# A change to a kernel

A Trainium2 kernel in raw Bass. Each change is traced through the code before it is run; then its result is given, and at the end why.

## The inputs

From the reference program:

~~~python
kernel_name = 'mk_prb_d1_jaxref_r8_0198f3'
~~~

The reference program's inputs, by name, type and shape:

~~~text
L0_attn_x: float32 [8, 512, 128]
L0_attn_Wq: float32 [128, 128]
L0_attn_bq: float32 [128]
L0_attn_Wk: float32 [128, 128]
L0_attn_bk: float32 [128]
L0_attn_Wv: float32 [128, 128]
L0_attn_bv: float32 [128]
L0_attn_Wo: float32 [128, 128]
L0_attn_bo: float32 [128]
L0_attn_attn_scale: float32 [1]
L0_ffn_Wr: float32 [128, 8]
L0_ffn_W1: float32 [8, 128, 512]
L0_ffn_b1: float32 [8, 512]
L0_ffn_W2: float32 [8, 512, 128]
L0_ffn_b2: float32 [8, 128]
L0_ffn_fw1: float32 [128, 512]
L0_ffn_fb1: float32 [512]
L0_ffn_fw2: float32 [512, 128]
L0_ffn_fb2: float32 [128]
~~~

## The kernel

This version passes the check below. Parts that the changes do not touch are left out, as marked.

~~~python
from contextlib import ExitStack
import concourse.bass as bass
from concourse import mybir
ALU = mybir.AluOpType
ACT = mybir.ActivationFunctionType
AX = mybir.AxisListType
F32 = mybir.dt.float32
BF16 = mybir.dt.bfloat16
I32 = mybir.dt.int32
P = 128
B, T = 8, 512
TOK = B * T
TPB = T // P
NT = TOK // P
H, D = 16, 8
G = 4
W = 32
CHUNK = 64
F = 512
FC = F // P
E, TOPK = 8, 2
CAP = max(int(1.25 * (1024 * TOPK / E)), 4)
# ... lines 23 to 27 left out
FAR = 1.0e6
# ... lines 29 to 34 left out
class Count:
    def __init__(self, sem, base=0):
        self.sem, self.base, self.n = sem, base, 0
    def inc(self, ins):
        self.n += 1
        ins.then_inc(self.sem, 1)
        return ins
    def wait(self, eng):
        eng.wait_ge(self.sem, self.base + self.n)
def moe_attention_kernel(nc, x, Wq, bq, Wk, bk, Wv, bv, Wo, bo, attn_scale,
# ... lines 45 to 47 left out
    xnT_d = nc.dram_tensor("xnT_d", (P, TOK), F32, kind="Internal").ap()
# ... lines 49 to 54 left out
    with ctx:
        def sb(name, shape, dt=F32, c=ctx):
            return c.enter_context(nc.sbuf_tensor(name, shape, dt))
        def banks(name, n, c, dt=F32):
            return c.enter_context(nc.psum_tensor(name, [P, n, 512], dt))
        def sem(name):
            return ctx.enter_context(nc.semaphore(name))
        s_pass = sem("waits_passed")
        x_all = sb("x_all", [P, NT, P])
        yfb_all = sb("yfb_all", [P, NT, P])
# ... lines 65 to 67 left out
        BC = [("b2", E * P), ("fb2", P), ("bv", P), ("bo", P)]
# ... lines 69 to 75 left out
        NBR = E * FC + FC + 2
        bT = sb("bT", [P, NBR])
        idx = sb("idx", [P, TOPK, NT], I32)
        wgt = sb("wgt", [P, TOPK + 1, NT])
        qT = sb("qT", [P, 2, H, T], BF16)
        kT = sb("kT", [P, 2, H, T], BF16)
        v_s = sb("v_s", [P, 2, TPB, H, W])
        g1 = sb("g1", [P, 2, TOPK, TPB, P])
# ... lines 84 to 102 stand in the diff
        rstd = sb("rstd", [P, NT], c=c1)
        mhalf = sb("mhalf", [P, NT], c=c1)
        qs = sb("qs", [P, 2, T], c=c1)
# ... lines 106 to 130 stand in the diff
        s_wl = sem("weights_loaded")
        s_rows = sem("rows_loaded")
        s_scl = sem("scale_loaded")
        s_bcr = sem("broadcast_rows_loaded")
        s_const = sem("consts_ready")
# ... lines 136 to 142 left out
        a_ld = [sem(f"qkx_loaded{i}") for i in range(2)]
# ... lines 144 to 161 left out
        s_xl = [sem(f"xnT_loaded{i}") for i in range(2)]
# ... lines 163 to 166 left out
        s_g = sem("gelu_done")
        s_y = sem("yfb_in_psum")
        s_yc = sem("yfb_copied")
        s_z = sem("shifted_logits")
        s_e = sem("exp_logits")
# ... lines 172 to 177 stand in the diff
        s_xtc = sem("xgT_ready")
        s_h2 = sem("expert_h_in_psum")
        s_g2 = sem("expert_gelu_done")
        s_y2 = sem("expert_y_in_psum")
        s_y2c = sem("expert_y_ready")
        s_yst = sem("expert_y_stores_done")
# ... lines 184 to 189 stand in the diff
                    r = 32 * a + D * c
                    sp.dma_start(qT[r:r + D, slot, :, :],
                                 qp_d[a].rearrange("(h d) t -> d h t", d=D)[:, :, bass.ds(nb * T, T)]).then_inc(sem, 16)
                    sp.dma_start(kT[r:r + D, slot, :, :],
                                 kp_d[c].rearrange("(h d) t -> d h t", d=D)[:, :, bass.ds(nb * T, T)]).then_inc(sem, 16)
# ... lines 195 to 202 stand in the diff
            def _(sp):
                sp.sem_inc(s_st[0], 1)
                sp.sem_inc(s_st[1], 1)
                sp.sem_inc(s_xst[0], 1)
                sp.sem_inc(s_xst[1], 1)
                for c in range(4):
                    t0 = c * NT // 4
                    sp.dma_start(x_all[:, t0:t0 + NT // 4, :],
                                 x_rows[t0 * P:(t0 + NT // 4) * P, :].rearrange("(n p) c -> p n c", p=P)).then_inc(s_x[c], 16)
                    if c == 0:
                        for n, w in enumerate((Wq, Wk, Wv, Wo)):
                            sp.dma_start(wn[:, n, :], w).then_inc(s_wn, 16)
                        sp.dma_start(brows[0:E * FC, :], b1.rearrange("e (c p) -> (e c) p", p=P)).then_inc(s_rows, 16)
                        sp.dma_start(brows[FB1C:FB1C + FC, :], fb1.rearrange("(c p) -> c p", p=P)).then_inc(s_rows, 16)
                        sp.dma_start(brows[BQC:BQC + 1, :], bq.rearrange("(a p) -> a p", a=1)).then_inc(s_rows, 16)
                        sp.dma_start(brows[BKC:BKC + 1, :], bk.rearrange("(a p) -> a p", a=1)).then_inc(s_rows, 16)
                        sp.dma_start(scale_s[:, :],
                                     attn_scale.rearrange("(a p) -> a p", a=1).to_broadcast([P, 1])).then_inc(s_scl, 16)
                        sp.dma_start(wr_s[:, :], Wr).then_inc(s_wl, 16)
                sp.dma_start(bc[:, 0:E * P],
                             b2.rearrange("(a e) p -> a (e p)", a=1).to_broadcast([P, E * P])).then_inc(s_bcr, 16)
                for name, v in (("fb2", fb2), ("bv", bv), ("bo", bo)):
                    sp.dma_start(bc[:, bc_at[name]:bc_at[name] + P],
                                 v.rearrange("(a p) -> a p", a=1).to_broadcast([P, P])).then_inc(s_bcr, 16)
                sp.dma_start(fw1_s[:, :], fw1).then_inc(b_w, 16)
# ... lines 228 to 240 left out
                for k in range(2):
                    sp.dma_start(kT[QROWS:SROWS, k, :, :].rearrange("p h (a t) -> p (h a) t", t=P),
                                 ones_bf[0:2, :].unsqueeze(1).to_broadcast([2, H * T // P, P])).then_inc(s_clq, 16)
                with sp.Fori(0, B // 2) as i:
                    for k in range(2):
# ... lines 246 to 248 left out
                        sp.dma_start(xnT_d[:, bass.ds(n * T, T)], xnT[:, k, :]).then_inc(s_xst[k], 16)
# ... lines 250 to 252 left out
                        sp.sem_inc(s_pass, 1)
                        for m, d in enumerate((qp_d, kp_d)):
                            sp.dma_start(d.rearrange("j p t -> p j t")[:, :, bass.ds(n * T, T)],
                                         parts[:, k, m, :, :]).then_inc(s_st[k], 16)
                for k in range(2):
# ... lines 258 to 269 stand in the diff
                ch = Count(s_c0)
                pool.sem_inc(s_xnc, 1)
                ch.inc(pool.memset(ident[:, :], 0.0))
                ch.inc(pool.memset(after_bf[:, :], 0.0))
                ch.inc(pool.memset(keep_min[:, :], HUGE))
                pool.memset(g1[:, :, :, :, :], 0.0).then_inc(s_zero, 1)
                pool.memset(ones_bf[:, :], 1.0).then_inc(s_const, 1)
                pool.memset(ones_nt[:, :], 1.0).then_inc(s_const, 1)
                ch.wait(pool)
                pool.affine_select(out=ident[:, :], in_=ident[:, :], compare_op=ALU.not_equal, fill=1.0,
                                   base=0, pattern=[[-1, P]], channel_multiplier=1).then_inc(s_const, 1)
                pool.affine_select(out=after_bf[:, :], in_=after_bf[:, :], compare_op=ALU.is_ge, fill=-1.0,
                                   base=0, pattern=[[1, P]], channel_multiplier=-1).then_inc(s_const, 1)
                for lo, base, step, channel, fill in ((CHUNK, -CHUNK, 0, 1, 0.0), (CHUNK, CHUNK, 1, -1, 0.0),
                                                      (0, 0, 1, -1, 0.0), (0, CHUNK - 1, 0, -1, HUGE)):
                    half = keep_min[:, lo:lo + CHUNK]
                    ch.inc(pool.affine_select(out=half, in_=half, compare_op=ALU.is_ge, fill=fill, base=base,
                                              pattern=[[step, CHUNK]], channel_multiplier=channel))
                    ch.wait(pool)
                for e in range(E):
                    ins = pool.memset(w8[:, e:e + 1], float(E - e))
                ins.then_inc(s_const, 1)
                ch.inc(pool.memset(mhalf[:, :], -0.5))
                ch.wait(pool)
# ... lines 294 to 297 left out
                def keep(i, k):
                    n = 2 * i + k
                    pool.wait_ge(s_xn, n + 1)
                    pool.tensor_copy(xn_all[:, bass.ds(n * TPB, TPB), :], xn_s[:, k, :, :]).then_inc(s_xnc, 1)
# ... lines 302 to 313 left out
                ch.wait(pool)
                pool.affine_select(out=ident_bf[:, :], in_=ident_bf[:, :], compare_op=ALU.not_equal, fill=1.0,
                                   base=0, pattern=[[-1, P]], channel_multiplier=1).then_inc(b_c, 1)
                for lo, base, step, channel, fill in ((0, 0, -1, 1, MASKED), (0, CHUNK - 1, 0, -1, MASKED),
# ... lines 318 to 321 left out
                    ch.wait(pool)
# ... lines 323 to 328 left out
            def _(dve):
# ... lines 330 to 333 left out
                def layer_norm(n, k, ch):
# ... lines 335 to 337 left out
                    for j in range(TPB):
                        ins = dve.tensor_scalar(xn_s[:, k, j, :],
# ... lines 340 to 345 left out
                    ch.wait(dve)
                    dve.sem_inc(s_xn, 1)
                def statistics(c):
                    tiles = range(c * NT // 4, (c + 1) * NT // 4)
                    dve.wait_ge(s_x[c], 16)
                    for t in tiles:
                        ins = dve.bn_stats(stats[:, t, :], x_all[:, t, :])
                    ins.then_inc(s_bs, 1)
                    dve.wait_ge(s_bs, 3 * c + 1)
                    for t in tiles:
                        ins = dve.bn_aggr(mv[:, t, :], stats[:, t, :])
                    ins.then_inc(s_bs, 1)
                    dve.wait_ge(s_bs, 3 * c + 2)
                    dve.tensor_scalar(vare[:, tiles[0]:tiles[-1] + 1], mv[:, tiles[0]:tiles[-1] + 1, 1], EPS, None,
                                      ALU.add).then_inc(s_bs, 1)
                def batch(i, k, ch, last=False):
                    n = 2 * i + k
                    for m, col in ((0, BQC), (1, BKC)):
                        dve.wait_ge(s_qk, 2 * n + m + 1)
                        if m == 0:
                            dve.tensor_scalar(qs[:, m, :], pq[:, m, :], bT[:, col:col + 1], scale_s[:, :],
                                              ALU.add, ALU.mult).then_inc(s_qs, 1)
                        else:
                            dve.tensor_scalar(qs[:, m, :], pq[:, m, :], bT[:, col:col + 1], None,
                                              ALU.add).then_inc(s_qs, 1)
# ... lines 371 to 378 left out
                    dve.tensor_copy(logits[:, bass.ds(n * TPB, TPB), :],
                                    pl[:, 0, 0:TPB * E].rearrange("p (j e) -> p j e", e=E)).then_inc(s_lc, 1)
# ... lines 381 to 386 left out
                def fallback_out(f):
                    dve.wait_ge(s_y, f + 1)
                    dve.tensor_tensor(yfb_all[:, bass.ds((2 * f + 1) * TPB, TPB), :],
                                      py[:, 0, :].rearrange("p (j c) -> p j c", c=P),
                                      bcast("fb2").unsqueeze(1).to_broadcast([P, TPB, P]), ALU.add).then_inc(s_yc, 1)
                PER = 2 * TPB
                ch = Count(s_dv)
# ... lines 394 to 396 left out
                assert ch.n == PER // 2
# ... lines 398 to 400 left out
                batch(0, 0, Count(s_dv, PER // 2))
# ... lines 402 to 404 left out
                with dve.Fori(0, B // 2 - 1) as i:
                    cl = Count(s_dv, PER + i * PER)
                    batch(i, 1, cl)
                    batch(i, 2, cl)
                    assert cl.n == PER
                batch(B // 2 - 1, 1, None, last=True)
# ... lines 411 to 481 stand in the diff
                act.activation(wT[:, :, :], pq[:, 0, :].rearrange("p (w c) -> p w c", c=P), ACT.Copy).then_inc(s_wtc, 1)
                act.wait_ge(s_wt, 2)
                act.activation(bT[:, :], pl[:, 0, 0:NBR], ACT.Copy).then_inc(s_wtc, 1)
                act.sem_inc(s_g, 1)
# ... lines 486 to 489 left out
                def gelus(i, k, chunks):
                    for c in chunks if k == 1 else ():
                        act.wait_ge(s_h, FC * i + c + 1)
                        act.activation(hfb[:, c, :], ph[:, c % 2, :], ACT.Gelu,
                                       bias=bT[:, FB1C + c:FB1C + c + 1]).then_inc(s_g, 1)
# ... lines 495 to 514 left out
                act.activation(pr[:, :, :], tmp[:, :, :], ACT.Exp).then_inc(s_e, 1)
            @block.tensor
            def _(pe):
# ... lines 518 to 524 left out
                pe.transpose(pl[:, 0, 0:NBR], brows[:, :], ident[0:NBR, 0:NBR]).then_inc(s_wt, 1)
                def fb_first(f, chunks):
                    for c in chunks:
                        if c >= 2:
                            pe.wait_ge(s_g, FC * f + c)
                        pe.matmul(ph[:, c % 2, :], fw1_s[:, c * P:(c + 1) * P], xnT[:, 1, :],
                                  start=True, stop=True).then_inc(s_h, 1)
                def fb_second(f, tiles):
                    if 0 in tiles:
                        pe.wait_ge(s_g, FC * f + FC + 1)
                        pe.wait_ge(s_yc, f + 1)
                    for t in tiles:
                        for c in range(FC):
                            mm = pe.matmul(py[:, 0, t * P:(t + 1) * P], hfb[:, c, t * P:(t + 1) * P],
                                           fw2_s[:, c, :], start=(c == 0), stop=(c == FC - 1))
                    if TPB - 1 in tiles:
                        mm.then_inc(s_y, 1)
# ... lines 542 to 546 left out
                def batch(i, k, last=False):
# ... lines 548 to 553 left out
                    for j in range(TPB):
                        mm = pe.matmul(pl[:, 0, j * E:(j + 1) * E], xnT[:, k % 2, j * P:(j + 1) * P], wr_s[:, :],
                                       start=True, stop=True)
                    mm.then_inc(s_lg, 1)
                    if k == 1:
                        fb_first(i, (0, 1))
                    elif k == 2:
                        fb_second(i, (0, 1))
                    if not last:
                        transpose_xn(n + 1, k + 1)
                    if k == 1:
                        fb_first(i, (2, 3))
                    elif k == 2:
                        fb_second(i, (2, 3))
                transpose_xn(0, 0)
                pe.wait_ge(s_wl, 16)
                pe.wait_ge(s_wtc, 2)
                batch(0, 0)
                pe.wait_ge(b_w, 32)
                with pe.Fori(0, B // 2 - 1) as i:
                    for k in (1, 2):
# ... lines 575 to 591 stand in the diff
        hT = sb("hT", [P, 2, FC, CAP], c=cm)
# ... lines 593 to 599 stand in the diff
        cp = sb("cp", [P, 2, 8, P], BF16, c=cm)
        half = sb("half", [P, 2, HS, 8, P // 2], BF16, c=cm)
        quarter = sb("quarter", [P, HS, 8, P // 4], BF16, c=cm)
        eighth = sb("eighth", [P, HS, 8, P // 8], BF16, c=cm)
        negm = sb("negm", [P, H, TPB], c=cm)
        shift = sb("shift", [P, 2, H, TPB], BF16, c=cm)
        shT = sb("shT", [P, 2, P], BF16, c=cm)
        pm = banks("pm", 6, cm)
# ... lines 608 to 613 stand in the diff
        b_m = sem("b_block_maxima")
        b_cp = sem("b_odd_slot_copied")
        b_h = sem("b_odd_slot_halved")
        b_q = sem("b_odd_maxima_steps")
        b_n = sem("b_negated_maxima")
        b_hi = sem("b_shift_high")
        b_sh = sem("b_shift_ready")
        b_t = sem("b_shift_in_psum")
        b_tc = sem("b_shiftT_ready")
        b_st = [sem(f"b_shift_stored{i}") for i in range(2)]
        def slot_pieces(s):
            out, at = [], 0
            for h in range(H):
                for qt in range(TPB):
                    done, n = 0, TPB - qt
                    while done < n:
                        g = at // 8
                        m = min(n - done, 4 - at % 4)
                        if g == s:
                            out.append((h, qt, qt + done, m, at % 8))
                        at += m
                        done += m
            return out
        with cm, nc.Block() as block:
            @block.sync
            def _(sp):
                def next_qk(p, k):
                    sp.wait_ge(b_s, p * NS + NS)
                    sp.sem_inc(s_pass, 1)
                    load_qk(sp, B - 2 - p + 2 * k, k, b_ld[k])
                HB = B // 4
                with sp.Fori(1, HB) as i:
                    for k in range(2):
# ... lines 647 to 653 stand in the diff
                        next_qk(B // 2 + 2 * i + k, k)
                        for j in range(2):
                            e = 2 * (2 * i + k) + j
                            sp.wait_ge(s_y2, e + 1)
                            sp.sem_inc(s_pass, 1)
                            sp.dma_start(w1_s[:, j, :], W1.rearrange("e d f -> (e d) f")[bass.ds(e * P, P), :]).then_inc(s_we[j], 16)
                            sp.dma_start(w2_s[:, j, :, :],
                                         W2.rearrange("e f d -> (e f) d")[bass.ds(e * F, F), :].rearrange("(c p) n -> p c n", p=P)).then_inc(s_we[j], 16)
                            sp.dma_start(xg_s[:, j, 0:2, :],
                                         xg_d[bass.ds(e * CAP, 2 * P), :].rearrange("(s p) c -> p s c", p=P)).then_inc(s_we[j], 16)
                            sp.dma_start(xg_s[0:CAP - 2 * P, j, 2, :],
                                         xg_d[bass.ds(e * CAP + 2 * P, CAP - 2 * P), :]).then_inc(s_we[j], 16)
                sp.wait_ge(b_st[1], 16 * (B // 2) + 1)
                load_shifts(sp, 0, 0)
            @block.gpsimd
            def _(pool):
                pool.sem_inc(s_yst, 2)
# ... lines 671 to 676 stand in the diff
                            out=xg_d[:, :], out_offset=bass.IndirectOffsetOnAxis(ap=idx[:, a, t:t + 1], axis=0),
                            in_=xn_all[:, t, :], in_offset=None,
                            bounds_check=SLOTS - 1, oob_is_err=False).then_inc(s_sc, 16)
                with pool.Fori(0, E // 2) as i:
                    for k in range(2):
                        e = 2 * i + k
                        pool.wait_ge(s_y2c, e + 2)
                        pool.dma_start(y_d[bass.ds(e * CAP, 2 * P), :].rearrange("(s p) c -> p s c", p=P),
                                       y_s[:, k, 0:2, :]).then_inc(s_ys[k], 16)
                        pool.dma_start(y_d[bass.ds(e * CAP + 2 * P, CAP - 2 * P), :],
                                       y_s[0:CAP - 2 * P, k, 2, :]).then_inc(s_ys[k], 16)
# ... lines 688 to 690 left out
            def _(dve):
# ... lines 692 to 696 left out
                def odd_maxima(n, k, h, step):
                    dve.wait_ge(b_q, 3 * (2 * n + h) + step + 4)
                    if step == 0:
# ... lines 700 to 705 left out
                    else:
                        odd = blkmax[:, k, :].rearrange("p (t o b) -> p t o b", o=2, b=8)[:, HS * h:HS * (h + 1), 1, :]
                        dve.tensor_reduce(odd, eighth[:, :, :, :], AX.X, ALU.max).then_inc(b_q, 1)
# ... lines 709 to 712 left out
                def row_maxima(n, k):
                    dve.wait_ge(b_q, 6 * n + 4)
                    dve.wait_ge(b_m, n * (NS // 2) + 2)
                    dve.wait_ge(b_sh, n + 1)
                    v, at = blkmax[:, 1 - k, :].rearrange("p (h b) -> p h b", h=H), 0
                    for qt in range(TPB):
                        ins = dve.tensor_reduce(negm[:, :, qt], v[:, :, at:at + TPB - qt], AX.X, ALU.max, negate=True)
                        at += TPB - qt
                        ins.then_inc(b_n, 1)
# ... lines 722 to 737 left out
                def maxima(n, k, extra):
                    for s in range(NS):
                        if s % 2 == 0:
                            dve.wait_ge(b_s, 2 * NS + n * NS + s + 1)
                            dve.tensor_reduce(blkmax[:, k, s * 8:s * 8 + 8],
                                              pm[:, slot_bank(s):slot_bank(s) + 2, :].rearrange("p a (b c) -> p (a b) c", c=P),
                                              AX.X, ALU.max).then_inc(b_m, 1)
                            if s >= 2:
                                halve(n, s // 2 - 1)
                            finish(n, k, s)
                        if s in (12, 14, 16):
                            odd_maxima(n, k, 0, (s - 12) // 2)
                        if s in extra:
                            extra[s]()
                def expert_out(e, j):
                    dve.wait_ge(s_y2, e + 3)
                    dve.wait_ge(s_yst, e + 1)
                    dve.tensor_tensor(y_s[:, j, 0:2, :], py[:, 0, 0:2 * P].rearrange("p (s c) -> p s c", c=P),
                                      bc[:, bass.ds(e * P, P)].unsqueeze(1).to_broadcast([P, 2, P]), ALU.add)
                    dve.tensor_tensor(y_s[0:CAP - 2 * P, j, 2, :], py[0:CAP - 2 * P, 0, 2 * P:3 * P],
                                      bc[0:CAP - 2 * P, bass.ds(e * P, P)], ALU.add).then_inc(s_y2c, 1)
                def fallback_out(n):
                    dve.wait_ge(s_y, B // 2 + n + 1)
# ... lines 761 to 767 stand in the diff
                with dve.Fori(0, B // 4) as i:
                    for k in range(2):
                        n = 2 * i + k
                        maxima(B // 2 + n, k, {9: lambda: expert_out(2 * n, 0),
                                               19: lambda: expert_out(2 * n + 1, 1)})
# ... lines 773 to 775 left out
            def _(act):
# ... lines 777 to 781 left out
                def shift_rows(n, k, i):
# ... lines 783 to 785 left out
                    act.dma_start(sh_d.rearrange("b r t -> (b r) t")[bass.ds((B + 1 - n - 2 * k) * P, P), :], shT[:, k, :]).then_inc(b_st[k], 16)
                def copy_odd(n, s):
                    act.wait_ge(b_s, 2 * NS + n * NS + s + 1)
# ... lines 789 to 791 left out
                def gelu(e, j, c):
                    act.wait_ge(s_h2, FC * e + c + 1)
                    act.activation(hT[:, j, c, :], ph[:, c % 2, 0:CAP], ACT.Gelu,
                                   bias=bT[:, bass.ds(B1C + e * FC + c, 1)]).then_inc(s_g2, 1)
                with act.Fori(0, B // 4) as i:
                    for k in range(2):
                        n = 2 * i + k
                        for s in range(1, NS, 2):
                            copy_odd(n, s)
                            if s in FB1:
                                c = FB1.index(s)
                                act.wait_ge(s_h, FC * (B // 2 + n) + c + 1)
                                act.activation(hf[:, c, :], ph[:, c % 2, :], ACT.Gelu,
                                               bias=bT[:, FB1C + c:FB1C + c + 1]).then_inc(s_g, 1)
# ... lines 806 to 827 left out
            def _(pe):
                pe.sem_inc(b_s, 2 * NS)
# ... lines 830 to 832 left out
                def scores(n, k, s):
                    pe.wait_ge(b_cp if s % 2 else b_m, n * (NS // 2) + s // 2 + 1)
# ... lines 835 to 841 left out
                    for h, qt, kt, m, at in slot_pieces(s):
                        bank, c0 = slot_bank(s) + at // 4, (at % 4) * P
# ... lines 844 to 852 left out
                def batch_maxima(n, k, i, between):
                    pe.wait_ge(b_ld[k], 16 * 18 * (i + 1))
                    for s in range(NS):
                        scores(n, k, s)
                        for piece in between.get(s, ()):
                            piece()
                        if s == TS:
                            transpose_shifts(n)
                def fb_first(n, k, i, c):
                    if c == 0:
                        pe.wait_ge(s_xl[k], 16 * i + 16)
                        pe.wait_ge(s_yc, B // 2 + n + 1)
                    elif c == 1:
# ... lines 866 to 872 stand in the diff
                        pe.wait_ge(s_g, FC * (B // 2 + n) + FC + h)
                    for c in range(FC // 2 * h, FC // 2 * (h + 1)):
                        mm = pe.matmul(py[:, 0, t * P:(t + 1) * P], hf[:, c, t * P:(t + 1) * P],
                                       fw2_s[:, c, :], start=(c == 0), stop=(c == FC - 1))
                    if t == TPB - 1 and h == 1:
                        mm.then_inc(s_y, 1)
                def ex_turn(e, j, n):
                    pe.wait_ge(s_we[j], 64 * n + 64)
                    pe.wait_ge(s_g2, FC * e + 1)
                    pe.wait_ge(b_tc, B // 2 + n + 1)
                    for s, (s0, rows) in enumerate(ST):
                        mm = pe.transpose(p_turn[:, s0:s0 + rows], xg_s[0:rows, j, s, :], ident[0:rows, 0:rows])
                    mm.then_inc(s_xt, 1)
                def ex_first(e, j, c):
# ... lines 887 to 890 left out
                    elif c >= 2:
                        pe.wait_ge(s_g2, FC * e + c)
                    pe.matmul(ph[:, c % 2, 0:CAP], w1_s[:, j, c * P:(c + 1) * P], xgT[:, j, :],
                              start=True, stop=True).then_inc(s_h2, 1)
                def ex_second(e, j, s, h):
                    if s == 0:
                        pe.wait_ge(s_g2, FC * e + FC + h)
                    s0, n = ST[s]
                    for c in range(FC // 2 * h, FC // 2 * (h + 1)):
                        mm = pe.matmul(py[0:n, 0, s * P:(s + 1) * P], hT[:, j, c, s0:s0 + n],
# ... lines 901 to 916 stand in the diff
                        between = {}
                        for j in range(2):
                            e, o = 2 * n + j, EX0[j]
                            between.setdefault(o, []).append(lambda e=e, j=j: ex_turn(e, j, n))
                            for c in range(FC):
                                between.setdefault(o + 1 + c, []).append(lambda e=e, j=j, c=c: ex_first(e, j, c))
                            for s in range(len(ST)):
                                for h in range(2):
                                    at = min(o + 5 + 2 * s + h, o + 9)
                                    between.setdefault(at, []).append(lambda e=e, j=j, s=s, h=h: ex_second(e, j, s, h))
                        between.setdefault(TS, []).append(lambda: pe.wait_ge(s_g2, FC * (2 * n + 2) + 1))
                        batch_maxima(B // 2 + n, k, i + B // 4, between)
                transpose_shifts(B)
        c12.close()
        c2 = ExitStack()
        pb = sb("pb", [P, RING, UNIT], c=c2)
        o_raw = sb("o_raw", [P, 2, T], c=c2)
        rd = sb("rd", [P, 2, TPB, G], c=c2)
        oq = sb("oq", [P, 2, TPB, H, D], c=c2)
        oT = sb("oT", [P, T], c=c2)
# ... lines 937 to 979 left out
        with c2, nc.Block() as block:
            @block.sync
            def _(sp):
                sp.wait_ge(b_st[0], 16 * (B // 2) + 17)
                load_shifts(sp, 1, 1)
                with sp.Fori(1, B // 2) as i:
                    for k in range(2):
# ... lines 987 to 993 left out
                        sp.dma_start(xT2[:, k, :], xnT_d[:, bass.ds(n * T, T)]).then_inc(a_ld[k], 16)
            @block.gpsimd
            def _(pool):
                pool.sem_inc(a_ost, 2)
                STEPS = 8
                def rest(i, k):
# ... lines 1000 to 1002 left out
                    def step(ins):
                        ch.inc(ins)
                        ch.wait(pool)
# ... lines 1006 to 1056 left out
            def _(dve):
# ... lines 1058 to 1061 left out
                def new_v(n, k):
                    dve.wait_ge(a_v, n + 3)
                    dve.tensor_tensor(v_s[:, k % 2, :, :, 0:D],
                                      pv[:, 0, :].rearrange("p (j h d) -> p j h d", h=H, d=D),
                                      bcast("bv").rearrange("p (h d) -> p h d", d=D).unsqueeze(1).to_broadcast([P, TPB, H, D]),
                                      ALU.add).then_inc(a_vc, 1)
# ... lines 1068 to 1084 left out
                def normalise(gg, k, g):
# ... lines 1086 to 1088 left out
                    dve.reciprocal(rd[:, g % 2, :, :], o4[:, :, :, D]).then_inc(a_rd, 1)
                    dve.wait_ge(a_rd, gg + 1)
                    for j in range(TPB):
                        ins = dve.tensor_tensor(oq[:, k % 2, j, g * G:(g + 1) * G, :], o4[:, j, :, 0:D],
                                                rd[:, g % 2, j, :].unsqueeze(2).to_broadcast([P, G, D]), ALU.mult)
                    ins.then_inc(a_oq, 1)
# ... lines 1095 to 1097 left out
                def result(n, k):
# ... lines 1099 to 1101 left out
                    dve.tensor_tensor(res[:, k % 2, :, :], pv[:, 0, :].rearrange("p (j c) -> p j c", c=P),
                                      acc[:, k % 2, :, :], ALU.add).then_inc(a_res, 1)
# ... lines 1104 to 1131 left out
            def _(pe):
# ... lines 1133 to 1187 left out
                def group(i, k, g, behind=NGR):
                    before = (i, k - (g == 0), (g - 1) % NGR)
                    if g == 0:
                        pe.wait_ge(a_ld[k % 2], 16 * 20 * (i + k // 2) + 32)
# ... lines 1192 to 1222 left out
def kernel(**inputs):
# ... lines 1224 to 1229 left out
    for name in _INS:
        a = _np.ascontiguousarray(inputs[name])
        arrays[f"in_{name}_dram"] = a
        args.append(nc.dram_tensor(f"in_{name}_dram", a.shape, _mybir.dt.from_np(a.dtype), kind="ExternalInput").ap())
    for i, (shape, dtype) in enumerate(_OUTS):
        dt = _mybir.dt.from_np(_np.dtype(dtype))
        args.append(nc.dram_tensor(f"out_{i}_dram", shape, dt, kind="ExternalOutput").ap())
# ... lines 1237 to 1239 left out
~~~

## The check

Each version is built for the chip and then run in the instruction-level simulator with its race detector on. The run must end, and the outputs must be finite and agree with the reference within bounds. A version can fail by a data race, a semaphore race, a deadlock, NaN or inf, wrong values, a read of memory that it has not written, or a refusal by the build. The simulator fills memory that was never written with NaN and refuses most reads of bytes that still belong to an earlier tile.

## Change 1, to the kernel above

~~~diff
--- before.py
+++ after.py
@@ -84,19 +84,32 @@
         xT2 = sb("xT2", [P, 2, T])
         c12 = ctx.enter_context(ExitStack())
         xn_all = sb("xn_all", [P, NT, P], c=c12)
-        xT1 = sb("xT1", [P, 2, T], c=c12)
         fw1_s = sb("fw1_s", [P, F], c=c12)
         fw2_s = sb("fw2_s", [P, FC, P], c=c12)
         hide = sb("hide", [P, P], BF16, c=c12)
         ident_bf = sb("ident_bf", [P, P], BF16, c=c12)
+        route = sb("route", [P, 3, NT * E], c=c12)
+        logits, pr, tmp = (route[:, j, :].rearrange("p (n e) -> p n e", e=E) for j in range(3))
+        ones_bf = sb("ones_bf", [P, P], BF16, c=c12)
+        after_bf = sb("after_bf", [P, P], BF16, c=c12)
+        tmp2 = sb("tmp2", [P, NT, E], c=c12)
+        m1 = sb("m1", [P, NT, E], c=c12)
+        m2 = sb("m2", [P, NT, E], c=c12)
+        assign = sb("assign", [P, NT, E], c=c12)
+        slotk = sb("slotk", [P, NT, E], c=c12)
+        w8 = sb("w8", [P, E], c=c12)
+        rsm = sb("rsm", [P, 8, NT], c=c12)
+        elig = sb("elig", [P, 2, NT], BF16, c=c12)
+        escan = sb("escan", [P, 2, NT], BF16, c=c12)
+        ones_nt = sb("ones_nt", [P, NT], c=c12)
+        ovf = sb("ovf", [P, NT], c=c12)
+        mx, sm, p1, p2, fb, fbn, t1, t2 = (rsm[:, j, :] for j in range(8))
         c1 = ExitStack()
         hfb = sb("hfb", [P, FC, T], c=c1)
         xn_s = sb("xn_s", [P, 2, TPB, P], c=c1)
         xnT = sb("xnT", [P, 2, T], c=c1)
         wr_s = sb("wr_s", [P, E], c=c1)
         brows = sb("brows", [NBR, P], c=c1)
-        ones_bf = sb("ones_bf", [P, P], BF16, c=c1)
-        after_bf = sb("after_bf", [P, P], BF16, c=c1)
         stats = sb("stats", [P, NT, 6], c=c1)
         mv = sb("mv", [P, NT, 2], c=c1)
         vare = sb("vare", [P, NT], c=c1)
@@ -106,25 +119,10 @@
         rem = sb("rem", [P, 2, T], c=c1)
         wn = rem[:, 0, :].rearrange("p (w c) -> p w c", w=4)
         parts = sb("parts", [P, 2, 2, NPARTS, T], BF16, c=c1)
-        logits = sb("logits", [P, NT, E], c=c1)
-        pr = sb("pr", [P, NT, E], c=c1)
-        tmp = sb("tmp", [P, NT, E], c=c1)
-        tmp2 = sb("tmp2", [P, NT, E], c=c1)
-        m1 = sb("m1", [P, NT, E], c=c1)
-        m2 = sb("m2", [P, NT, E], c=c1)
-        assign = sb("assign", [P, NT, E], c=c1)
-        slotk = sb("slotk", [P, NT, E], c=c1)
-        w8 = sb("w8", [P, E], c=c1)
-        rsm = sb("rsm", [P, 8, NT], c=c1)
-        elig = sb("elig", [P, 2, NT], BF16, c=c1)
-        escan = sb("escan", [P, 2, NT], BF16, c=c1)
-        ones_nt = sb("ones_nt", [P, NT], c=c1)
-        ovf = sb("ovf", [P, NT], c=c1)
         pt = banks("pt", 1, c1)
         pq = banks("pq", 2, c1)
         pl = banks("pl", 1, c1)
         ph = banks("ph", 2, c1)
-        pw = banks("pw", 1, c1)
         py = banks("py", 1, c1)
         s_x = [sem(f"x_loaded{i}") for i in range(4)]
         s_wn = sem("wn_loaded")
@@ -172,6 +170,8 @@
         s_el = sem("eligible_ready")
         s_rk = sem("rank_in_psum")
         s_ix = sem("slots_ready")
+        s_rc = sem("routing_chain")
+        s_rr = sem("ranks_read")
         s_sc = sem("rows_scattered")
         s_we = [sem(f"expert_loaded{i}") for i in range(2)]
         s_xt = sem("xgT_in_psum")
@@ -184,6 +184,8 @@
         s_ys = [sem(f"expert_y_stored{i}") for i in range(2)]
         def bcast(name, n=P):
             return bc[:, bc_at[name]:bc_at[name] + n]
+        def bc8(a):
+            return a.unsqueeze(2).to_broadcast([P, NT, E])
         def load_qk(sp, nb, slot, sem):
             for a in range(NPARTS):
                 for c in range(NPARTS):
@@ -195,8 +197,6 @@
         def load_shifts(sp, n, k):
             sp.dma_start(qT[QROWS:SROWS, k, :, :],
                          sh_d.rearrange("b (a r) t -> (b a) (r t)", a=2)[bass.ds(2 * n, 2), :].rearrange("a (h t) -> a h t", h=H)).then_inc(a_ld[k], 16)
-        def rank_bank(e):
-            return (pl if e % 2 else pw)[:, 0, 0:NT]
         B1C, FB1C, BQC, BKC = 0, E * FC, E * FC + FC, E * FC + FC + 1
         with c1, nc.Block() as block:
             @block.sync
@@ -258,12 +258,10 @@
                     sp.wait_ge(s_st[k], 32 * (B // 2) + 1)
                     sp.wait_ge(s_xst[k], 16 * (B // 2) + 1)
                 for j in range(2):
-                    sp.dma_start(xT1[:, j, :], xnT_d[:, 2 * j * T:(2 * j + 1) * T]).then_inc(s_xl[j], 16)
+                    sp.dma_start(xT2[:, j, :], xnT_d[:, 2 * j * T:(2 * j + 1) * T]).then_inc(s_xl[j], 16)
                 sp.wait_ge(s_clq, 16 * (2 * NPARTS * 2 + 2))
                 for slot in range(2):
                     load_qk(sp, B - 2 + slot, slot, b_ld[slot])
-                for k in range(2):
-                    sp.dma_start(xT2[:, k, :], xnT_d[:, k * T:(k + 1) * T]).then_inc(a_ld[k], 16)
                 sp.wait_ge(s_xgz, 32)
             @block.gpsimd
             def _(pool):
@@ -411,71 +409,11 @@
                 ch = Count(s_dv, PER * (B // 2))
                 dve.wait_ge(s_lc, B + 1)
                 dve.wait_ge(s_const, 5)
-                def bc8(a):
-                    return a.unsqueeze(2).to_broadcast([P, NT, E])
-                mx, sm, p1, p2, fb, fbn, t1, t2 = (rsm[:, j, :] for j in range(8))
-                w8b = w8[:, :].unsqueeze(1).to_broadcast([P, NT, E])
-                def step(ins):
-                    ch.inc(ins)
-                    ch.wait(dve)
-                ch.inc(dve.memset(fb, 0.0))
-                step(dve.tensor_reduce(mx, logits[:, :, :], AX.X, ALU.max))
+                dve.memset(fb, 0.0)
+                ch.inc(dve.tensor_reduce(mx, logits[:, :, :], AX.X, ALU.max))
+                ch.wait(dve)
                 dve.tensor_tensor(tmp[:, :, :], logits[:, :, :], bc8(mx), ALU.subtract).then_inc(s_z, 1)
                 fallback_out(B // 2 - 1)
-                dve.wait_ge(s_e, 1)
-                step(dve.tensor_reduce(sm, pr[:, :, :], AX.X, ALU.add))
-                step(dve.reciprocal(sm, sm))
-                step(dve.tensor_tensor(pr[:, :, :], pr[:, :, :], bc8(sm), ALU.mult))
-                for m, p, mask in ((0, p1, m1), (1, p2, m2)):
-                    step(dve.tensor_reduce(p, pr[:, :, :], AX.X, ALU.max))
-                    step(dve.tensor_tensor(tmp[:, :, :], pr[:, :, :], bc8(p), ALU.is_equal))
-                    step(dve.tensor_tensor(tmp[:, :, :], tmp[:, :, :], w8b, ALU.mult))
-                    step(dve.tensor_reduce(t1, tmp[:, :, :], AX.X, ALU.max))
-                    step(dve.tensor_tensor(mask[:, :, :], tmp[:, :, :], bc8(t1), ALU.is_equal))
-                    if m == 0:
-                        step(dve.scalar_tensor_tensor(out=pr[:, :, :], in0=mask[:, :, :], scalar=-2.0,
-                                                      in1=pr[:, :, :], op0=ALU.mult, op1=ALU.add))
-                step(dve.tensor_tensor(assign[:, :, :], m1[:, :, :], m2[:, :, :], ALU.add))
-                step(dve.tensor_tensor(t1, p1, p2, ALU.add))
-                step(dve.tensor_scalar(t1, t1, 1e-9, None, ALU.max))
-                step(dve.reciprocal(t1, t1))
-                ch.inc(dve.tensor_tensor(p1, p1, t1, ALU.mult))
-                ch.inc(dve.tensor_tensor(p2, p2, t1, ALU.mult))
-                def slots_of(e):
-                    ch.inc(dve.tensor_scalar(slotk[:, :, e], rank_bank(e), float(e * CAP - 1), None, ALU.add))
-                for e in range(E):
-                    a = e % 2
-                    step(dve.scalar_tensor_tensor(out=elig[:, a, :], in0=fb, scalar=0.0, in1=assign[:, :, e],
-                                                  op0=ALU.is_equal, op1=ALU.mult))
-                    dve.tensor_tensor_scan(escan[:, a, :], ones_nt[:, :], elig[:, a, :], 0.0,
-                                           ALU.mult, ALU.add).then_inc(s_el, 1)
-                    if e > 0:
-                        slots_of(e - 1)
-                    dve.wait_ge(s_rk, e + 1)
-                    step(dve.scalar_tensor_tensor(out=ovf[:, :], in0=rank_bank(e), scalar=float(CAP),
-                                                  in1=elig[:, a, :], op0=ALU.is_gt, op1=ALU.mult))
-                    step(dve.tensor_tensor(fb, fb, ovf[:, :], ALU.max))
-                slots_of(E - 1)
-                ch.inc(dve.tensor_scalar(fbn, fb, -1.0, 1.0, ALU.mult, ALU.add))
-                step(dve.tensor_copy(wgt[:, 2, :], fb))
-                both = ((0, p1, m1, tmp, t1), (1, p2, m2, tmp2, t2))
-                for m, p, mask, prod, t in both:
-                    ch.inc(dve.tensor_tensor(prod[:, :, :], slotk[:, :, :], mask[:, :, :], ALU.mult))
-                ch.wait(dve)
-                for m, p, mask, prod, t in both:
-                    ch.inc(dve.tensor_reduce(t, prod[:, :, :], AX.X, ALU.add))
-                    ch.inc(dve.tensor_tensor(wgt[:, m, :], p, fbn, ALU.mult))
-                ch.wait(dve)
-                for m, p, mask, prod, t in both:
-                    ch.inc(dve.tensor_tensor(t, t, fbn, ALU.mult))
-                ch.wait(dve)
-                for m, p, mask, prod, t in both:
-                    ch.inc(dve.scalar_tensor_tensor(out=t, in0=fb, scalar=FAR, in1=t, op0=ALU.mult, op1=ALU.add))
-                ch.wait(dve)
-                for m, p, mask, prod, t in both:
-                    ch.inc(dve.tensor_copy(idx[:, m, :], t))
-                ch.wait(dve)
-                dve.sem_inc(s_ix, 1)
             @block.scalar
             def _(act):
                 act.wait_ge(s_wt, 1)
@@ -575,17 +513,13 @@
                         batch(i, k)
                 batch(B // 2 - 1, 1, last=True)
                 fb_second(B // 2 - 1, range(TPB))
-                for e in range(E):
-                    a = e % 2
-                    pe.wait_ge(s_el, e + 1)
-                    pe.matmul(rank_bank(e), ones_bf[:, :], escan[:, a, :], start=True, stop=False)
-                    pe.matmul(rank_bank(e), after_bf[:, :], elig[:, a, :], start=False, stop=True).then_inc(s_rk, 1)
         NS = H * 10 // 8
         HS = NS // 4
         TS = 17
         EX0 = (0, 10)
         FB1 = (1, 3, 5, 7)
         FB2 = 9
+        CAP0 = 7
         def slot_bank(s):
             return 4 if s % 2 else 2 * (s // 2 % 2)
         cm = ExitStack()
@@ -593,7 +527,8 @@
         hf = hT[:, :, :, :].rearrange("p j c t -> p (j c t)")[:, 0:FC * T].rearrange("p (c t) -> p c t", c=FC)
         w1_s = sb("w1_s", [P, 2, F], c=cm)
         w2_s = sb("w2_s", [P, 2, FC, P], c=cm)
-        xg_s = sb("xg_s", [P, 2, 3, P], c=cm)
+        assert NT * E == 2 * P
+        xg_s = route[:, :, :].rearrange("p j n -> p (j n)").rearrange("p (k s c) -> p k s c", s=3, c=P)
         xgT = sb("xgT", [P, 2, CAP], c=cm)
         y_s = sb("y_s", [P, 2, 3, P], c=cm)
         blkmax = sb("blkmax", [P, 2, H * 10], c=cm)
@@ -608,6 +543,7 @@
         ph = banks("ph2", 2, cm)
         py = ph[:, 0:1, :]
         p_turn = ph[:, 1, 0:CAP]
+        p_rank = ph[:, 1, 0:NT]
         p_shift = ph[:, 1, 0:P // 2].bitcast(BF16)
         b_i = sem("b_first_maxima_ready")
         b_s = sem("b_scores_in_psum")
@@ -647,7 +583,10 @@
                         next_qk(2 * i + k, k)
                         sp.wait_ge(s_y, B // 2 - 1 + 2 * i + k)
                         sp.sem_inc(s_pass, 1)
-                        sp.dma_start(xT1[:, k, :], xnT_d[:, bass.ds((4 * i + 2 * k) * T, T)]).then_inc(s_xl[k], 16)
+                        sp.dma_start(xT2[:, k, :], xnT_d[:, bass.ds((4 * i + 2 * k) * T, T)]).then_inc(s_xl[k], 16)
+                for k in range(2):
+                    sp.wait_ge(s_y, B - 1 + k)
+                    sp.dma_start(xT2[:, k, :], xnT_d[:, k * T:(k + 1) * T]).then_inc(a_ld[k], 16)
                 sp.wait_ge(s_sc, 16 * TOPK * NT)
                 with sp.Fori(0, HB) as i:
                     for k in range(2):
@@ -671,6 +610,7 @@
                 pool.memset(cp[:, 1, :, :], 0.0).then_inc(b_i, 1)
                 pool.memset(half[:, 1, 0:HS - 1, :, :].bitcast(F32), 0.0).then_inc(b_i, 1)
                 pool.memset(blkmax[:, 1, :], 0.0).then_inc(b_i, 1)
+                pool.wait_ge(s_ix, 1)
                 for t in range(NT):
                     for a in range(TOPK):
                         pool.indirect_dma_start(
@@ -761,7 +701,89 @@
                     dve.tensor_tensor(yfb_all[:, bass.ds(2 * n * TPB, TPB), :],
                                       py[:, 0, :].rearrange("p (j c) -> p j c", c=P),
                                       bcast("fb2").unsqueeze(1).to_broadcast([P, TPB, P]), ALU.add).then_inc(s_yc, 1)
-                with dve.Fori(0, B // 4) as i:
+                ch = Count(s_rc)
+                def step(ins):
+                    ch.inc(ins)
+                    ch.wait(dve)
+                def normalise_probs():
+                    dve.wait_ge(s_e, 1)
+                    step(dve.tensor_reduce(sm, pr[:, :, :], AX.X, ALU.add))
+                    step(dve.reciprocal(sm, sm))
+                    step(dve.tensor_tensor(pr[:, :, :], pr[:, :, :], bc8(sm), ALU.mult))
+                w8b = w8[:, :].unsqueeze(1).to_broadcast([P, NT, E])
+                def best(p):
+                    step(dve.tensor_reduce(p, pr[:, :, :], AX.X, ALU.max))
+                    step(dve.tensor_tensor(tmp[:, :, :], pr[:, :, :], bc8(p), ALU.is_equal))
+                def first_of_equals(mask):
+                    step(dve.tensor_tensor(tmp[:, :, :], tmp[:, :, :], w8b, ALU.mult))
+                    step(dve.tensor_reduce(t1, tmp[:, :, :], AX.X, ALU.max))
+                    step(dve.tensor_tensor(mask[:, :, :], tmp[:, :, :], bc8(t1), ALU.is_equal))
+                def without_best():
+                    step(dve.scalar_tensor_tensor(out=pr[:, :, :], in0=m1[:, :, :], scalar=-2.0,
+                                                  in1=pr[:, :, :], op0=ALU.mult, op1=ALU.add))
+                    step(dve.tensor_reduce(p2, pr[:, :, :], AX.X, ALU.max))
+                def second_best():
+                    step(dve.tensor_tensor(tmp[:, :, :], pr[:, :, :], bc8(p2), ALU.is_equal))
+                def weights():
+                    ch.inc(dve.tensor_tensor(assign[:, :, :], m1[:, :, :], m2[:, :, :], ALU.add))
+                    step(dve.tensor_tensor(t1, p1, p2, ALU.add))
+                    step(dve.tensor_scalar(t1, t1, 1e-9, None, ALU.max))
+                    step(dve.reciprocal(t1, t1))
+                    ch.inc(dve.tensor_tensor(p1, p1, t1, ALU.mult))
+                    step(dve.tensor_tensor(p2, p2, t1, ALU.mult))
+                def overflow(e):
+                    dve.wait_ge(s_rk, e + 1)
+                    dve.tensor_scalar(slotk[:, :, e], p_rank, float(e * CAP - 1), None, ALU.add).then_inc(s_rr, 1)
+                    step(dve.scalar_tensor_tensor(out=ovf[:, :], in0=p_rank, scalar=float(CAP),
+                                                  in1=elig[:, e % 2, :], op0=ALU.is_gt, op1=ALU.mult))
+                    step(dve.tensor_tensor(fb, fb, ovf[:, :], ALU.max))
+                def eligible(e):
+                    step(dve.scalar_tensor_tensor(out=elig[:, e % 2, :], in0=fb, scalar=0.0, in1=assign[:, :, e],
+                                                  op0=ALU.is_equal, op1=ALU.mult))
+                    dve.tensor_tensor_scan(escan[:, e % 2, :], ones_nt[:, :], elig[:, e % 2, :], 0.0,
+                                           ALU.mult, ALU.add).then_inc(s_el, 1)
+                both = ((0, p1, m1, tmp, t1), (1, p2, m2, tmp2, t2))
+                def chosen_slots():
+                    dve.wait_ge(s_rr, E)
+                    ch.inc(dve.tensor_scalar(fbn, fb, -1.0, 1.0, ALU.mult, ALU.add))
+                    ch.inc(dve.tensor_copy(wgt[:, 2, :], fb))
+                    for m, p, mask, prod, t in both:
+                        ch.inc(dve.tensor_tensor(prod[:, :, :], slotk[:, :, :], mask[:, :, :], ALU.mult))
+                    ch.wait(dve)
+                def kept_slots():
+                    for m, p, mask, prod, t in both:
+                        ch.inc(dve.tensor_reduce(t, prod[:, :, :], AX.X, ALU.add))
+                        ch.inc(dve.tensor_tensor(wgt[:, m, :], p, fbn, ALU.mult))
+                    ch.wait(dve)
+                def skip_others():
+                    for m, p, mask, prod, t in both:
+                        ch.inc(dve.tensor_tensor(t, t, fbn, ALU.mult))
+                    ch.wait(dve)
+                    for m, p, mask, prod, t in both:
+                        ch.inc(dve.scalar_tensor_tensor(out=t, in0=fb, scalar=FAR, in1=t, op0=ALU.mult, op1=ALU.add))
+                    ch.wait(dve)
+                    for m, p, mask, prod, t in both:
+                        ch.inc(dve.tensor_copy(idx[:, m, :], t))
+                    ch.wait(dve)
+                    dve.sem_inc(s_ix, 1)
+                def routing(s):
+                    for at, piece in enumerate((normalise_probs, lambda: best(p1), lambda: first_of_equals(m1),
+                                                without_best, second_best, lambda: first_of_equals(m2), weights)):
+                        if s == at:
+                            piece()
+                    if CAP0 < s <= CAP0 + E:
+                        overflow(s - CAP0 - 1)
+                    if CAP0 <= s < CAP0 + E:
+                        eligible(s - CAP0)
+                    if s >= CAP0 + E:
+                        for at, piece in enumerate((chosen_slots, kept_slots, skip_others)):
+                            if s == CAP0 + E + at:
+                                piece()
+                first = {s: lambda s=s: routing(s) for s in range(NS - 2)}
+                first[18] = lambda: fallback_out(0)
+                maxima(0, 0, first)
+                maxima(1, 1, {18: lambda: fallback_out(1)})
+                with dve.Fori(1, B // 4) as i:
                     for k in range(2):
                         n = 2 * i + k
                         maxima(n, k, {18: lambda: fallback_out(n)})
@@ -866,7 +888,7 @@
                         pe.wait_ge(b_tc, n + 1)
                     else:
                         pe.wait_ge(s_g, FC * (B // 2 + n) + c)
-                    pe.matmul(ph[:, c % 2, :], fw1_s[:, c * P:(c + 1) * P], xT1[:, k, :],
+                    pe.matmul(ph[:, c % 2, :], fw1_s[:, c * P:(c + 1) * P], xT2[:, k, :],
                               start=True, stop=True).then_inc(s_h, 1)
                 def fb_second(n, t, h):
                     if t == 0:
@@ -901,16 +923,27 @@
                                        w2_s[:, j, c, :], start=(c == 0), stop=(c == FC - 1))
                     if s == len(ST) - 1 and h == 1:
                         mm.then_inc(s_y2, 1)
-                with pe.Fori(0, B // 4) as i:
-                    for k in range(2):
-                        n = 2 * i + k
-                        between = {}
-                        for c in range(FC):
-                            between[FB1[c]] = [lambda n=n, k=k, i=i, c=c: fb_first(n, k, i, c)]
-                        for t in range(TPB):
-                            for h in range(2):
-                                between.setdefault(FB2 + 2 * t + h, []).append(lambda n=n, t=t, h=h: fb_second(n, t, h))
-                        batch_maxima(n, k, i, between)
+                def rank(e):
+                    pe.wait_ge(s_el, e + 1)
+                    if e == 0:
+                        pe.wait_ge(s_g, FC * (B // 2) + FC + 1)
+                    pe.matmul(p_rank, ones_bf[:, :], escan[:, e % 2, :], start=True, stop=False)
+                    pe.matmul(p_rank, after_bf[:, :], elig[:, e % 2, :], start=False, stop=True).then_inc(s_rk, 1)
+                def with_fallback(i, k, between):
+                    n = 2 * i + k
+                    for c in range(FC):
+                        between.setdefault(FB1[c], []).append(lambda c=c: fb_first(n, k, i, c))
+                    for t in range(TPB):
+                        for h in range(2):
+                            between.setdefault(FB2 + 2 * t + h, []).append(lambda t=t, h=h: fb_second(n, t, h))
+                    batch_maxima(n, k, i, between)
+                first = {CAP0 + 2 + e: [lambda e=e: rank(e)] for e in range(E)}
+                first.setdefault(TS, []).append(lambda: pe.wait_ge(s_rr, E))
+                with_fallback(0, 0, first)
+                with_fallback(0, 1, {})
+                with pe.Fori(1, B // 4) as i:
+                    for k in range(2):
+                        with_fallback(i, k, {})
                 with pe.Fori(0, B // 4) as i:
                     for k in range(2):
                         n = 2 * i + k
~~~

### Trace

1. Hunks in order.
- SBUF: `xT1` goes. `route` (with views `logits`, `pr`, `tmp`), the routing tiles, `ones_bf` and `after_bf` move from `c1` to `c12`. PSUM bank `pw` and `rank_bank` go.
- Semaphores `s_rc` and `s_rr` are added; `bc8` moves outward.
- Block 1, SP: the first fallback inputs go to `xT2`; the `a_ld` loads leave.
- Block 1, DVE and PE: routing after `s_z` leaves, as do the rank matmuls.
- Block 2: `xg_s` becomes a view of `route`; `p_rank = ph[:, 1, 0:NT]`; SP reloads `xT2`; Pool waits on `s_ix`.
- Block 2, DVE: routing is spread over slots 0 to 17 of batch 0. PE: `rank(e)` at slots 9 to 16, a wait on `s_rr` at slot 17, and the loops start at 1.

2. Shapes and space. `route` is 3 × 256 = 768 fp32 per partition, and `xg_s` needs 2 × 3 × 128 = 768, so the view fits. The moved tiles add about 10.3 KB to `c12`; `xT1` (4096 bytes) and the old `xg_s` (3072) leave, so block 2 grows by about 3.2 KB. The declarations are partly left out, so no total can be formed. PSUM only shrinks.

3. Can an expert load overwrite `tmp` while routing uses it? SP waits `s_sc >= 16 * TOPK * NT`; the scatters follow `pool.wait_ge(s_ix, 1)`; `s_ix` is raised after the last `ch.wait(dve)` of `skip_others`. ACT's `Exp` on `pr` and `tmp` is covered by `s_e`. That chain closes it. Whether left-out lines of block 1 wait on `s_ix` cannot be seen.

4. `xT2` serves fallback first, attention later. `s_y` reaches 4 in block 1, then 5+n after batch n. The loop's i=1 loads wait for 5 and 6 (batches 0 and 1), correct for slots 0 and 1. The reloads wait for `B - 1 + k`, that is 7 and 8, batches 2 and 3, the last users of slots 0 and 1. `a_ld` receives the same increments before the shift loads. Batch 3's fallback needs no later SP action, so SP cannot block itself.

5. The DVE chain by slot. Slots 0 to 6 run probabilities to `weights`; `step` waits on `s_rc` after each dependent operation. In `weights`, `assign` and `p1` are increments whose totals the following `step` covers. `fb` is memset in block 1 ahead of the awaited `tensor_reduce`, and is first read in block 2. Slot 7 runs `eligible(0)`; slot 8 runs `overflow(0)` then `eligible(1)`; slot 15 runs `overflow(7)` and `chosen_slots`; slots 16 and 17 finish. `range(NS - 2)` with NS=20 covers 0 to 17, and key 18 holds `fallback_out(0)`.

6. `elig` and `escan` have two slots. `eligible(2)` overwrites slot 0 only after `overflow(1)` waited `s_rk >= 2`, so rank 0's matmuls are finished. `overflow(e)` reads `elig[:, e % 2, :]` before that slot is rewritten. The `s_el` increment on the scan follows the awaited `elig` write.

7. Does anything wait in a circle? PE `rank(e)` at slot 9+e needs DVE slot 7+e. DVE slot 7+e needs `rank(e-1)` at PE slot 8+e, and `b_s` of no later score slot. For e=7 PE slot 16 needs DVE slot 14; DVE slot 15 then needs only that rank. The PE wait at slot 17 needs DVE slot 15. The printed waits advance.

8. Entry to bank 1. Fallback matmul c=3 writes `ph[:, 1, :]` at slot 7; `rank(0)` waits `s_g >= FC * (B // 2) + FC + 1` = 21. The count is 1 + 16 + 4 = 21, all four gelus of batch 0. `fb_second` writes bank 0, so the start flag of a rank matmul leaves its accumulation alone: the Trainium skill's PSUM page limits the clearing to the bank written.

9. Between ranks, `rank(e+1)` waits `s_el >= e+2`. That scan is issued after `overflow(e)` has stepped through both reads of `p_rank`. Ranks 0 to 6 are therefore fully read before the next overwrite.

10. What protects rank 7? No `rank(8)` or `eligible(8)` exists. The guard is `first.setdefault(TS, []).append(lambda: pe.wait_ge(s_rr, E))`, after which `batch_maxima` calls `transpose_shifts(0)`, whose target by declaration is `p_shift = ph[:, 1, 0:P // 2]`, the same bank and overlapping columns. In `overflow(7)`, `dve.tensor_scalar(slotk[:, :, e], p_rank, ...).then_inc(s_rr, 1)` is the first reader and carries the eighth increment. The second reader comes after it: `dve.scalar_tensor_tensor(out=ovf[:, :], in0=p_rank, ...)`, counted only on `s_rc`. PE never waits on `s_rc`. So `s_rr == 8` says the first read is complete and nothing about the second.

11. Does another PE wait cover that second read? Score slot 16 waits `b_m >= 9`. Taking two initial credits, as `row_maxima`'s `n * (NS // 2) + 2` suggests, this means DVE maxima through slot 12. Slot 17 waits on `b_cp`, copies through slot 15, made by ACT; the printed part of `copy_odd` waits on PE's scores. Neither covers DVE's slot-15 extra piece. `fb_second` waits on `s_g`, from ACT. None of these orders the second read.

12. The body of `transpose_shifts` is left out. It presumably waits for the shift, which comes from `row_maxima` on the previous batch's `blkmax`. Only if that shift were finished on DVE in slot 16 or later would the wait follow the read. The printed prerequisites of `row_maxima` are the previous batch's maxima and odd steps, which permit an earlier slot. TS=17 also fits bank 1's availability in the expert batches, where a gelu wait stands at the same slot, so it does not show a late shift. This remains the uncertain link.

13. Consequence if unordered: DVE reads 32 columns of bank 1 while PE writes them. The Trainium skill's PSUM page states that a PE write against a VectorE read in one bank and quadrant collides, raises an error and gives wrong read data. The exposure is immediate, since the second read is issued directly behind the instruction that releases PE.

14. Remaining places. `chosen_slots` waits `s_rr >= E`, which completes `slotk`. `kept_slots` and `skip_others` wait between dependent groups. Batch 1 uses `{18: fallback_out(1)}`, and the PE and DVE loops from 1 cover n = 2 and 3 as before. Matmul operands are bf16 in SBUF with a PSUM output; the DVE operations on `p_rank` take one PSUM input each. These are legal.

15. Weighing. The one unprotected access on the printed lines is the last `ovf` read of `p_rank` against the shift transpose at slot 17. A data race on PSUM bank 1 is forecast, tempered by the unseen waits in `transpose_shifts`; space and an unseen `s_ix` wait are lesser risks.

Verdict before the run: it fails with a data race (chance of passing: 39 in 100).

### Result

The version failed with a data race.

~~~text
PsumBankConflict: PSUM bank conflict (core 0): PE WRITE(ph2) and the earlier DVE READ(ph2) both use PSUM bank 7, partitions 0-31, and nothing orders them: the earlier instruction is DVE instruction #250 and engine PE is only synchronized with DVE instructions through #249.
Prior Instruction I-1696 : DVE TensorScalarPtr out=[dt.float32@ovf_set:[[32, 128], [1, 32]]] in=[dt.float32@ph2_set+512:[[1024, 128], [1, 32]], 320, dt.bfloat16@elig_set+32:[[64, 128], [1, 32]]] op0=AluOpType.is_gt reverse0=False op1=AluOpType.mult reverse1=False apply_transpose=False is_tensor_scalar_addr=False is_scalar_tensor_tensor=True is_tensor_tensor_scan=False negate_second_output=False  update:S[routing_chain]++1
Current Instruction I-3159 :  PE Matmult wait:S[b_shiftT_ready]>=1 out=[dt.bfloat16@ph2_set+1024:[[2048, 128], [1, 128]]] in=[dt.bfloat16@ident_bf_set:[[128, 128], [1, 128]], dt.bfloat16@shift_set:[[128, 128], [1, 128]]] start_tensor_calc=True stop_tensor_calc=True is_transpose=True tile_size=(128, 128) tile_position=(0, 0)  update:S[b_shift_in_psum]++1
~~~

## Trying a fix

Step 10 found this: DVE #250 is the `ovf` read at `ph2` +512, its `elig` slot 1 matching e=7, and it raises only `routing_chain`. PE, ordered through #249, writes the shift transpose at bf16 offset 1024, the same bank. `s_rr` must follow both reads.

~~~diff
--- before.py
+++ after.py
@@ -734,7 +734,8 @@
                 def overflow(e):
                     dve.wait_ge(s_rk, e + 1)
+                    ch.inc(dve.scalar_tensor_tensor(out=ovf[:, :], in0=p_rank, scalar=float(CAP),
+                                                    in1=elig[:, e % 2, :], op0=ALU.is_gt, op1=ALU.mult))
                     dve.tensor_scalar(slotk[:, :, e], p_rank, float(e * CAP - 1), None, ALU.add).then_inc(s_rr, 1)
-                    step(dve.scalar_tensor_tensor(out=ovf[:, :], in0=p_rank, scalar=float(CAP),
-                                                  in1=elig[:, e % 2, :], op0=ALU.is_gt, op1=ALU.mult))
+                    ch.wait(dve)
                     step(dve.tensor_tensor(fb, fb, ovf[:, :], ALU.max))
                 def eligible(e):
~~~

The `slotk` read now comes last and carries `s_rr`, so PE's wait for `E` covers both reads on the in-order DVE queue. Counts stay the same: `ch.wait(dve)` still guards `ovf` before `fb`, `chosen_slots` still waits for `slotk`, and each next rank follows both reads through `s_el`. No space is added and no wait can form a circle. The remaining risk is a fault later in the run, such as the reuse of `xT2` or `xg_s`. Chance of passing: 85 in 100.

The patched version passed the check.

The pass confirms that `s_rr` on the later read orders PE behind both reads of `p_rank`; the patched version was not run on a chip. The fault is cured and the spread routing kept. Only the order of two DVE instructions changes, with no wait added; the release, still carried by the `slotk` read, now also follows the `ovf` read, which PE needed anyway. No printed place shows the same slip.

## Why change 1 failed

An awaited increment on a VectorE compute instruction vouches for that instruction and for VectorE's earlier instructions, not for what VectorE issues next. The message shows this rule in its count of DVE instructions, and the Trainium skill describes VectorE as a strict FIFO queue.

Before the change, ranks alternated between `pl` and `pw`, and the last ones had no later matmul of that block behind them.

A run of the failing version on the chip could go wrong: the skill's PSUM page says a TensorE write meeting a VectorE read in one bank and quadrant raises an error and spoils the read. An actual overlap is not run.

The trace in hindsight. Step 10 decided it, and the message confirms it.

Step 2 is off in "grows by about 3.2 KB": the moved tiles are 10272 bytes, less 7168, giving 3104. Step 9 holds, with one addition: the `ovf` read alone increments `s_rc`, and the first read is covered by DVE order. Step 12's list of the printed prerequisites of `row_maxima` is incomplete: it leaves out `dve.wait_ge(b_sh, n + 1)`.

Steps 11 and 12 rested on left-out lines: the credits on `b_m`, and the body of `transpose_shifts`. The result settles the doubt of step 12: PE is only synchronized with DVE instructions through #249, so no wait of PE ahead of the transpose orders it behind the second read. The patched version's pass clears the space doubt and the `s_ix` doubt of step 3 as far as the check goes.

To carry over. When a PSUM bank gains readers and is released by a semaphore, check that the awaited increment comes after every read, on one in-order engine by sitting on the last reader, a later compute instruction or a drain, or behind that engine's own wait for the last reader, or that another wait covers the reads behind it; and test the last trip separately, where no successor supplies another wait.
